# A change to a kernel

A Trainium2 kernel in raw Bass. Each change is traced through the code before it is run; then its result is given, and at the end why.

## The inputs

From the reference program:

~~~python
kernel_name = 'mk_recurrent_d1_jaxref_r8_d548a4'
~~~

The reference program's inputs, by name, type and shape:

~~~text
L0_attn_X: float32 [4, 1024, 128]
L0_attn_Wq: float32 [128, 1024]
L0_attn_Wk: float32 [128, 1024]
L0_attn_Wv: float32 [128, 1024]
L0_attn_Wpost: float32 [1024, 128]
L0_ffn_weight: float32 [128, 128]
L0_ffn_bias: float32 [128]
~~~

## The kernel

This version passes the check below.

~~~python
from contextlib import ExitStack
import concourse.bass as bass
from concourse import mybir
def gated_attention_kernel(nc, x, wq, wk, wv, wpost, ffn_w, ffn_b, ident_in, neg_eye_in, out):
    F32, F32R = mybir.dt.float32, mybir.dt.float32r
    ALU, ACT, AX = mybir.AluOpType, mybir.ActivationFunctionType, mybir.AxisListType
    P = 128
    B, S, D = x.shape
    HD = wq.shape[1]
    DH = 64
    HP = HD // (2 * DH)
    NP = B * HP
    NT = B * S // P
    KT = S // P
    HALF = 512
    NS = 2 * NP
    QT = HALF // P
    NB = S // P
    QBK = 4
    LN_EPS, Q_EPS, Q_MAX, QB = 1e-5, 1e-30, 7.5, 32
    xn_d = nc.dram_tensor("xn_scratch", (NT, P, D), F32, kind="Internal").ap()
    gate_d = nc.dram_tensor("gate_scratch", (NT, P, D), F32, kind="Internal").ap()
    att_d = nc.dram_tensor("att_scratch", (NP, P, S), F32, kind="Internal").ap()
    x_t = x.rearrange("b (t p) d -> p (b t) d", p=P)
    out_t = out.rearrange("b (t p) d -> p (b t) d", p=P)
    xn_t = xn_d.rearrange("t p d -> p t d")
    gate_t = gate_d.rearrange("t p d -> p t d")
    def extras(s, r):
        n, half = s // 2, s % 2
        spots = [[], [], [], [], []]
        if half == 0:
            if n + 1 < NP:
                spots[0].append(("qk"[r], n + 1, 0))
                spots[3].append(("qk"[r], n + 1, 1))
            if r == 0 and s > 0:
                spots[4].append(("den", s - 1))
            if r == 1 and n > 0:
                spots[4].append(("turn_x", n - 1))
        elif r == 0:
            if n + 1 < NP:
                spots[0].append(("v", n + 1, 0))
                spots[3].append(("v", n + 1, 1))
            spots[2].append(("den", s - 1))
            if n > 0:
                spots[4].append(("ffn", n - 1))
        else:
            if n == 0:
                spots[0].append(("w",))
            if n % HP in (4, 5) and n // HP + 1 < B:
                spots[0].append(("x", n // HP + 1, n % HP - 4))
            spots[2].append(("quant", n))
        if r == 1 and s + 1 < NS:
            spots[4].append(("turn", s + 1))
        return spots
    FILLS = [("v", 0, 0), ("v", 0, 1), ("turn", 0)]
    for s in range(NS):
        for r in (0, 1):
            for part in extras(s, r):
                FILLS += part
    FILLS += [("den", NS - 1), ("turn_x", NP - 1), ("ffn", NP - 1)]
    number = {use: i for i, use in enumerate(FILLS)}
    fill_number = {use: i for i, use in enumerate(u for u in FILLS if u[0] != "quant")}
    own = [slice(0, DH), slice(DH, P)]
    halves = (slice(0, HALF), slice(HALF, S))
    with ExitStack() as ctx:
        sb = lambda n, s, d=F32: ctx.enter_context(nc.sbuf_tensor(n, s, d))
        sem = lambda n: ctx.enter_context(nc.semaphore(n))
        w_q, w_k, w_v = (sb(f"w_{n}", [P, HD]) for n in "qkv")
        xT = [sb(f"xTs{b}", [P, S]) for b in range(B)]
        q_hi, q_lo, k_hi, k_lo = ([sb(f"{n}{z}", [P, S], F32R) for z in (0, 1)] for n in ("q_hi", "q_lo", "k_hi", "k_lo"))
        max_rows = [sb(f"max_rows{z}", [P, HALF], F32R) for z in (0, 1)]
        ones_r = sb("ones_r", [P, P], F32R)
        vals = [sb(f"vals{z}", [P, KT, P]) for z in (0, 1)]
        probs = [sb(f"probs{k}", [P, 2, HALF]) for k in range(KT)]
        prob_sum = [sb(f"prob_sum{z}", [P, 2, HALF]) for z in (0, 1)]
        raw = [sb(f"raw{z}", [P, HALF]) for z in (0, 1)]
        inv = [sb(f"inv_sum{z}", [P, HALF]) for z in (0, 1)]
        att = [sb(f"att{z}", [P, HALF]) for z in (0, 1)]
        half_maxes = sb("half_maxes", [P, 2, QT, 2])
        maxes = sb("maxes", [P, 2, DH])
        ident = sb("ident2", [P, P])
        ones = sb("ones", [P, DH])
        neg_eye = sb("neg_eye", [P, QT])
        x_in = sb("x_in", [P, NB, D])
        squares = sb("squares", [P, NB, D])
        xn = [sb(f"xn{b}", [P, NB, D]) for b in range(B)]
        stats = sb("stats", [P, 5, B, NB])
        ffn_in = sb("ffn_in", [P, D])
        exponent = sb("exponent", [P, 1])
        quant = [sb(f"quant{z}", [P, D]) for z in (0, 1)]
        tmp = [sb(f"quant_tmp{k}", [P, D]) for k in (0, 1)]
        blk_max, blk_inv = sb("blk_max", [P, NT + 1, QBK]), sb("blk_inv", [P, NT + 1, QBK])
        ffn_wq = sb("ffn_wq", [P, D])
        ffn_wT = sb("ffn_wT", [P, D])
        quant_T = sb("quant_T", [P, D])
        bias = sb("bias", [P, D])
        gate = [sb(f"gate{z}", [P, D]) for z in (0, 1)]
        scores = [ctx.enter_context(nc.psum_tensor(f"scores{u}", [P, 2, HALF], F32)) for u in (0, 1)]
        acc = ctx.enter_context(nc.psum_tensor("acc", [P, HALF], F32))
        peaks = ctx.enter_context(nc.psum_tensor("peaks", [P, 2, HALF], F32))
        extra = ctx.enter_context(nc.psum_tensor("extra", [P, HALF], F32))
        x_loaded, ident_loaded, consts_loaded = sem("x_loaded"), sem("ident_loaded"), sem("consts_loaded")
        ffn_w_loaded = sem("ffn_w_loaded")
        wq_loaded, wk_loaded, wv_loaded = sem("wq_loaded"), sem("wk_loaded"), sem("wv_loaded")
        ln_step, squared, centred = sem("ln_step"), sem("squared"), sem("centred")
        var_ready, root_ready, xn_ready, ln_saved = sem("var_ready"), sem("root_ready"), sem("xn_ready"), sem("ln_saved")
        xT_ready = sem("xT_ready")
        blocks_step, quant_step, w_quantised = sem("blocks_step"), sem("quant_step"), sem("w_quantised")
        gate_stored = [sem(f"gate_stored{z}") for z in (0, 1)]
        consts_set = sem("consts_set")
        first_filled = sem("first_filled")
        extra_filled, extra_read = sem("extra_filled"), sem("extra_read")
        peaks_filled, peaks_read = sem("peaks_filled"), sem("peaks_read")
        maxima_ready = sem("maxima_ready")
        highs_ready, lows_ready = sem("highs_ready"), sem("lows_ready")
        scores_ready, probs_ready, probs_summed = sem("scores_ready"), sem("probs_ready"), sem("probs_summed")
        pv_done, acc_read = sem("pv_done"), sem("acc_read")
        inverted, normalised = sem("inverted"), sem("normalised")
        stored = [sem(f"stored{z}") for z in (0, 1)]
        block = ctx.enter_context(nc.Block())
        N_SET = 4
        first = {("x", 0, 0): scores[0][:, 0, :], ("x", 0, 1): scores[0][:, 1, :],
                 ("q", 0, 0): scores[1][:, 0, :], ("q", 0, 1): scores[1][:, 1, :],
                 ("k", 0, 0): acc[:, :], ("k", 0, 1): extra[:, :]}
        FIRST = list(first)
        def above(eng, s, value):
            if value > 0:
                eng.wait_ge(s, value)
        def is_filled(eng, use):
            if use in first:
                eng.wait_ge(first_filled, FIRST.index(use) + 1)
            else:
                eng.wait_ge(extra_filled, fill_number[use] + 1)
        def bank(use):
            return first.get(use, extra[:, :])
        def is_read(eng, use):
            eng.wait_ge(extra_read, number[use] + 1)
        @block.sync
        def _(sp):
            def load_x(b):
                sp.dma_start(x_in[:, :, :], x[b].rearrange("(t p) d -> p t d", p=P)).then_inc(x_loaded, 16)
            def save_xn(b):
                sp.wait_ge(xn_ready, b + 1)
                sp.dma_start(xn_d[b * NB:(b + 1) * NB, :, :].rearrange("t p d -> p t d"), xn[b][:, :, :]).then_inc(ln_saved, 16)
            load_x(0)
            sp.dma_start(ffn_in[:, :], ffn_w).then_inc(ffn_w_loaded, 16)
            sp.dma_start(ident[:, :], ident_in).then_inc(ident_loaded, 16)
            sp.dma_start(w_q[:, :], wq).then_inc(wq_loaded, 16)
            sp.dma_start(w_k[:, :], wk).then_inc(wk_loaded, 16)
            sp.dma_start(w_v[:, :], wv).then_inc(wv_loaded, 16)
            sp.dma_start(neg_eye[:, :], neg_eye_in).then_inc(consts_loaded, 16)
            sp.dma_start(bias[:, :], ffn_b.rearrange("(a d) -> a d", a=1).broadcast_to([P, D])).then_inc(consts_loaded, 16)
            save_xn(0)
            load_x(1)
            def store_gate(t):
                is_read(sp, ("ffn", t))
                sp.dma_start(gate_d[t, :, :], gate[t % 2][:, :]).then_inc(gate_stored[t % 2], 16)
            def store_att(s):
                sp.wait_ge(normalised, s + 1)
                sp.dma_start(att_d[s // 2, :, halves[s % 2]], att[s % 2][:, :]).then_inc(stored[s % 2], 16)
            for s in range(NS):
                n, half = s // 2, s % 2
                if half == 1 and n % HP == 3 and n // HP + 1 < B:
                    save_xn(n // HP + 1)
                    if n // HP + 2 < B:
                        load_x(n // HP + 2)
                if s > 1:
                    store_att(s - 2)
                if half == 0 and n > 0:
                    store_gate(n - 1)
            store_att(NS - 2)
            store_att(NS - 1)
            store_gate(NP - 1)
            for z in (0, 1):
                sp.wait_ge(stored[z], 16 * NP)
                sp.wait_ge(gate_stored[z], 16 * NP // 2)
            sp.wait_ge(ln_saved, 16 * B)
        @block.tensor
        def _(pe):
            mm = nc.tensor.matmul
            col = [(0, 0), (0, DH)]
            row = [(0, 0), (DH, 0)]
            def fill(use):
                if use in first:
                    return first[use], first_filled
                above(pe, extra_read, number[use])
                return extra[:, :], extra_filled
            def has_xT(b):
                if b == 0:
                    pe.wait_ge(xT_ready, 2)
                else:
                    is_read(pe, ("x", b, 1))
            def project(use):
                name, n, half = use
                z, at = n % 2, (n % HP) * P
                w, filled = fill(use)
                pe.wait_ge(wq_loaded if name == "q" else wk_loaded, 16)
                has_xT(n // HP)
                weights = w_q if name == "q" else w_k
                for h in (0, 1):
                    last = mm(w[own[h], :], weights[:, at + h * DH:at + (h + 1) * DH], xT[n // HP][:, halves[half]],
                              start=True, stop=True, tile_position=col[h])
                last.then_inc(filled, 1)
            def project_v(use):
                _, n, half = use
                at = (n % HP) * P
                w, filled = fill(use)
                pe.wait_ge(wv_loaded, 16)
                has_xT(n // HP)
                for t in range(QT):
                    for h in (0, 1):
                        tokens = half * HALF + t * P + h * DH
                        last = mm(w[own[h], t * P:(t + 1) * P], xT[n // HP][:, tokens:tokens + DH], w_v[:, at:at + P],
                                  start=True, stop=True, tile_position=col[h])
                last.then_inc(filled, 1)
            def transpose_x(use):
                _, b, half = use
                w, filled = fill(use)
                pe.wait_ge(xn_ready, b + 1)
                for t in range(QT):
                    last = nc.tensor.transpose(w[:, t * P:(t + 1) * P], xn[b][:, half * QT + t, :], ident[:, :])
                last.then_inc(filled, 1)
            def sums(use):
                s = use[1]
                w, filled = fill(use)
                pe.wait_ge(probs_summed, 7 * s + 7)
                for h in (0, 1):
                    last = mm(w[own[h], :], ones[:, :], prob_sum[s % 2][:, h, :], start=True, stop=True, tile_position=col[h])
                last.then_inc(filled, 1)
            def turn(use):
                w, filled = fill(use)
                pe.wait_ge(maxima_ready, use[1] + 1)
                for h in (0, 1):
                    last = mm(w[own[h], 0:P], maxes[:, h, :], ident[:, :], start=True, stop=True, tile_position=col[h])
                last.then_inc(filled, 1)
            def turn_square(use, src):
                w, filled = fill(use)
                if use[0] == "w":
                    pe.wait_ge(w_quantised, 1)
                else:
                    is_read(pe, ("quant", use[1]))
                nc.tensor.transpose(w[:, 0:P], src, ident[:, :]).then_inc(filled, 1)
            def ffn(use):
                w, filled = fill(use)
                is_read(pe, ("turn_x", use[1]))
                mm(w[:, 0:D], quant_T[:, :], ffn_wT[:, :], start=True, stop=True).then_inc(filled, 1)
            def run(use):
                kind = use[0]
                if kind in ("q", "k"):
                    project(use)
                elif kind == "v":
                    project_v(use)
                elif kind == "x":
                    transpose_x(use)
                elif kind == "den":
                    sums(use)
                elif kind == "turn":
                    turn(use)
                elif kind == "turn_x":
                    turn_square(use, quant[use[1] % 2][:, :])
                elif kind == "quant":
                    pass
                elif kind == "w":
                    turn_square(use, ffn_wq[:, :])
                else:
                    ffn(use)
            def peak(s, f, h):
                n, z = s // 2, (s // 2) % 2
                t, keys = (s % 2) * QT + f // 2, halves[f % 2]
                if s % 2 == 0 and f == 0:
                    pe.wait_ge(highs_ready, 4 * n + 4)
                above(pe, peaks_read, 16 * s + 2 * f + h - 1)
                mm(peaks[:, h, :], q_hi[z][own[h], t * P:(t + 1) * P], k_hi[z][own[h], keys],
                   start=True, stop=True, tile_position=row[h]).then_inc(peaks_filled, 1)
            def score(s, j):
                z, qs, ks = (s // 2) % 2, halves[s % 2], slice(j * P, (j + 1) * P)
                if s + 1 < NS:
                    peak(s + 1, j, 0)
                if j == 0 and s < 2:
                    pe.wait_ge(lows_ready, 4)
                elif j == 0:
                    is_read(pe, ("k", s // 2, 1))
                above(pe, probs_ready, 8 * s + j - 1)
                w = scores[j % 2]
                for left, right, begins in ((k_hi, q_hi, True), (k_hi, q_lo, False), (k_lo, q_hi, False)):
                    for h in (1, 0):
                        mm(w[:, h, :], left[z][own[h], ks], right[z][own[h], qs], start=begins, stop=False, tile_position=row[h])
                if j == 0:
                    is_read(pe, ("turn", s))
                for h in (1, 0):
                    last = mm(w[:, h, :], ones_r[own[h], :], max_rows[s % 2][own[h], :], start=False, stop=True, tile_position=row[h])
                last.then_inc(scores_ready, 1)
                if s + 1 < NS:
                    peak(s + 1, j, 1)
            def weigh(s, j):
                if j == 0:
                    above(pe, acc_read, s)
                    is_read(pe, ("v", s // 2, 1))
                pe.wait_ge(probs_ready, 8 * s + j + 1)
                for h in (0, 1):
                    last = mm(acc[own[h], :], vals[(s // 2) % 2][:, j, own[h]], probs[j][:, h, :],
                              start=(j == 0), stop=(j == KT - 1), tile_position=col[h])
                last.then_inc(pv_done, 1)
            pe.wait_ge(ident_loaded, 16)
            for half in (0, 1):
                transpose_x(("x", 0, half))
            for name in "qk":
                for half in (0, 1):
                    project((name, 0, half))
            pe.wait_ge(consts_set, N_SET)
            for f in range(8):
                for h in (0, 1):
                    peak(0, f, h)
            for half in (0, 1):
                pe.wait_ge(lows_ready, 4)
                project_v(("v", 0, half))
            turn(("turn", 0))
            for s in range(NS):
                for r in (0, 1):
                    spots = extras(s, r)
                    for i in range(4):
                        score(s, 4 * r + i)
                    for i in range(5):
                        for use in spots[i]:
                            run(use)
                        if i < 4 and r == 1:
                            weigh(s, i)
                        elif i < 4 and s > 0:
                            weigh(s - 1, 4 + i)
            for i in range(4):
                weigh(NS - 1, 4 + i)
            for use in (("den", NS - 1), ("turn_x", NP - 1), ("ffn", NP - 1)):
                run(use)
        @block.scalar
        def _(act):
            sa = nc.scalar
            def square(b):
                act.wait_ge(centred, b + 1)
                sa.activation(squares[:, :, :], x_in[:, :, :], ACT.Square).then_inc(squared, 1)
            def root(b):
                act.wait_ge(var_ready, b + 1)
                sa.activation(stats[:, 2, b, :], stats[:, 1, b, :], ACT.Sqrt).then_inc(root_ready, 1)
            def copy_xT(use):
                _, b, half = use
                is_filled(act, use)
                sa.copy(xT[b][:, halves[half]], bank(use)).then_inc(xT_ready, 1)
            def copy_xT_later(use):
                _, b, half = use
                is_filled(act, use)
                sa.copy(xT[b][:, halves[half]], bank(use)).then_inc(extra_read, 1)
            def high(use):
                name, n, half = use
                is_filled(act, use)
                dst = (q_hi if name == "q" else k_hi)[n % 2]
                sa.copy(dst[:, halves[half]], bank(use)).then_inc(highs_ready, 1)
            def copy_v(use):
                _, n, half = use
                is_filled(act, use)
                sa.copy(vals[n % 2][:, half * QT:(half + 1) * QT, :].rearrange("p t e -> p (t e)"), bank(use)).then_inc(extra_read, 1)
            def copy_sums(s):
                above(act, normalised, s - 1)
                is_filled(act, ("den", s))
                sa.copy(inv[s % 2][:, :], extra[:, :]).then_inc(extra_read, 1)
            def copy_square(use, dst):
                is_filled(act, use)
                sa.copy(dst[:, :], extra[:, 0:P]).then_inc(extra_read, 1)
            def copy_acc(s):
                act.wait_ge(pv_done, 8 * s + 8)
                above(act, normalised, s - 1)
                sa.copy(raw[s % 2][:, :], acc[:, :]).then_inc(acc_read, 1)
            def exps(s, j):
                act.wait_ge(scores_ready, 8 * s + j + 1)
                if s > 0:
                    act.wait_ge(pv_done, 8 * (s - 1) + j + 1)
                    act.wait_ge(probs_summed, 7 * (s - 1) + max(1, j))
                sa.activation(probs[j][:, :, :], scores[j % 2][:, :, :], ACT.Exp, scale=DH ** -0.5).then_inc(probs_ready, 1)
            square(0)
            root(0)
            for half in (0, 1):
                copy_xT(("x", 0, half))
            for name in "qk":
                for half in (0, 1):
                    high((name, 0, half))
            for half in (0, 1):
                copy_v(("v", 0, half))
            for s in range(NS):
                n, half = s // 2, s % 2
                ahead = n + 1 < NP
                later = n // HP + 1
                for r in (0, 1):
                    for j in range(4 * r, 4 * r + 4):
                        exps(s, j)
                    if half == 0:
                        if ahead:
                            high(("qk"[r], n + 1, 0))
                            high(("qk"[r], n + 1, 1))
                        if r == 0 and s > 0:
                            copy_acc(s - 1)
                            copy_sums(s - 1)
                        if r == 0 and n % HP == 2 and later < B:
                            square(later)
                        if r == 1 and n > 0:
                            copy_square(("turn_x", n - 1), quant_T)
                        if r == 1 and n % HP == 2 and later < B:
                            root(later)
                    elif r == 0:
                        if ahead:
                            copy_v(("v", n + 1, 0))
                        copy_sums(s - 1)
                        if ahead:
                            copy_v(("v", n + 1, 1))
                        copy_acc(s - 1)
                    else:
                        if n == 0:
                            copy_square(("w",), ffn_wT)
                        if n % HP in (4, 5) and later < B:
                            copy_xT_later(("x", later, n % HP - 4))
            copy_acc(NS - 1)
            copy_sums(NS - 1)
            copy_square(("turn_x", NP - 1), quant_T)
        @block.gpsimd
        def _(pool):
            gp = nc.gpsimd
            gp.memset(ones[:, :], 1.0).then_inc(consts_set, 1)
            gp.memset(ones_r[:, :].bitcast(F32), 1.0).then_inc(consts_set, 1)
            gp.memset(maxes[:, :, :], 0.0).then_inc(consts_set, 1)
            gp.memset(exponent[:, :].bitcast(mybir.dt.int32), 0x7F800000).then_inc(consts_set, 1)
            def normalise(s):
                pool.wait_ge(inverted, 4 * s + 4)
                pool.wait_ge(acc_read, s + 1)
                above(pool, stored[s % 2], 16 * (s // 2))
                gp.tensor_tensor(att[s % 2][:, :], raw[s % 2][:, :], inv[s % 2][:, :], ALU.mult).then_inc(normalised, 1)
            for s in range(NS):
                for j in range(1, KT):
                    pool.wait_ge(probs_ready, 8 * s + j + 1)
                    if j == 1 and s > 1:
                        is_filled(pool, ("den", s - 2))
                    if j > 1:
                        pool.wait_ge(probs_summed, 7 * s + j - 1)
                    before = probs[0] if j == 1 else prob_sum[s % 2]
                    gp.tensor_tensor(prob_sum[s % 2][:, :, :], before[:, :, :], probs[j][:, :, :], ALU.add).then_inc(probs_summed, 1)
                    if j == 5 and s > 1:
                        normalise(s - 2)
            normalise(NS - 2)
            normalise(NS - 1)
        @block.vector
        def _(dve):
            v = nc.vector
            n_steps = [0]
            def chained(ins):
                n_steps[0] += 1
                ins.then_inc(ln_step, 1)
                dve.wait_ge(ln_step, n_steps[0])
            wide = lambda a: a.unsqueeze(2).broadcast_to([P, NB, D])
            def centre(b):
                mean = stats[:, 0, b, :]
                dve.wait_ge(x_loaded, 16 * b + 16)
                chained(v.tensor_reduce(mean, x_in[:, :, :], AX.X, ALU.add))
                chained(v.tensor_scalar(mean, mean, 1.0 / D, None, ALU.mult))
                v.tensor_tensor(x_in[:, :, :], x_in[:, :, :], wide(mean), ALU.subtract).then_inc(centred, 1)
            def variance(b):
                var = stats[:, 1, b, :]
                dve.wait_ge(squared, b + 1)
                chained(v.tensor_reduce(var, squares[:, :, :], AX.X, ALU.add))
                v.tensor_scalar(var, var, 1.0 / D, LN_EPS, ALU.mult, ALU.add).then_inc(var_ready, 1)
            def scale_rows(b):
                var, root, r, t = (stats[:, k, b, :] for k in (1, 2, 3, 4))
                dve.wait_ge(root_ready, b + 1)
                chained(v.reciprocal(r, root))
                chained(v.tensor_tensor(t, r, r, ALU.mult))
                chained(v.tensor_tensor(t, t, var, ALU.mult))
                chained(v.tensor_scalar(t, t, -0.5, 1.5, ALU.mult, ALU.add))
                chained(v.tensor_tensor(r, r, t, ALU.mult))
                v.tensor_tensor(xn[b][:, :, :], x_in[:, :, :], wide(r), ALU.mult).then_inc(xn_ready, 1)
            n_blocks = [0]
            def block_step(ins):
                n_blocks[0] += 1
                ins.then_inc(blocks_step, 1)
                dve.wait_ge(blocks_step, n_blocks[0])
            def blocks(b):
                dve.wait_ge(xn_ready, b + 1)
                ts = slice(b * NB, (b + 1) * NB)
                block_step(v.tensor_reduce(blk_max[:, ts, :].rearrange("p t c -> p (t c)"),
                                           xn[b][:, :, :].rearrange("p t (c q) -> p (t c) q", q=QB), AX.X, ALU.max,
                                           apply_absolute_value=True))
                block_step(v.tensor_scalar(blk_max[:, ts, :], blk_max[:, ts, :], 1.0 / Q_MAX, Q_EPS, ALU.mult, ALU.max))
                block_step(v.reciprocal(blk_inv[:, ts, :], blk_max[:, ts, :]))
            def blocks_w():
                dve.wait_ge(ffn_w_loaded, 16)
                block_step(v.tensor_reduce(blk_max[:, NT, :], ffn_in[:, :].rearrange("p (c q) -> p c q", q=QB), AX.X, ALU.max,
                                           apply_absolute_value=True))
                block_step(v.tensor_scalar(blk_max[:, NT, :], blk_max[:, NT, :], 1.0 / Q_MAX, Q_EPS, ALU.mult, ALU.max))
                block_step(v.reciprocal(blk_inv[:, NT, :], blk_max[:, NT, :]))
            def quantise(before, part, src, dst, q, g, tile, done_sem):
                blocked = lambda a: a.rearrange("p (c q) -> p c q", q=QB)
                spread = lambda a: a[:, tile, :].unsqueeze(2).broadcast_to([P, QBK, QB])
                word = lambda a: a.bitcast(mybir.dt.int32)
                done = [before + 5 * part]
                def step(ins):
                    ins.then_inc(quant_step, 1)
                    done[0] = done[0] + 1
                    dve.wait_ge(quant_step, done[0])
                h, f = (t[:, :] for t in tmp)
                BIG = 1.5 * 2.0 ** 24
                if part == 0:
                    step(v.tensor_tensor(blocked(q), blocked(src), spread(blk_inv), ALU.mult))
                    step(v.tensor_tensor(word(g), word(q), word(exponent[:, :]).broadcast_to([P, D]), ALU.bitwise_and))
                    step(v.tensor_scalar(h, g, 1.0, 0.0625, ALU.max, ALU.mult))
                    step(v.scalar_tensor_tensor(g, h, BIG, q, ALU.mult, ALU.add))
                    step(v.scalar_tensor_tensor(f, h, -BIG, g, ALU.mult, ALU.add))
                else:
                    step(v.tensor_tensor(q, q, f, ALU.subtract))
                    step(v.tensor_tensor(q, q, h, ALU.add))
                    step(v.scalar_tensor_tensor(q, q, 0.0, h, ALU.is_le, ALU.mult))
                    step(v.scalar_tensor_tensor(g, q, -2.0, f, ALU.mult, ALU.add))
                    v.tensor_tensor(blocked(dst), blocked(g), spread(blk_max), ALU.mult).then_inc(done_sem, 1)
            def quantise_tile(t, part):
                if part == 0:
                    dve.wait_ge(extra_read, number["quant", t])
                quantise(9 * (t + 1), part, xn[t // NB][:, t % NB, :], quant[t % 2][:, :], extra[:, 2 * P:3 * P], extra[:, 3 * P:4 * P],
                         t, extra_read)
            def gate_argument(t):
                is_filled(dve, ("ffn", t))
                above(dve, gate_stored[t % 2], 16 * (t // 2))
                v.tensor_tensor(gate[t % 2][:, :], extra[:, 0:D], bias[:, :], ALU.add).then_inc(extra_read, 1)
            def low(use):
                name, n, half = use
                z, cols = n % 2, halves[half]
                dve.wait_ge(highs_ready, 4 * n + 2 * "qk".index(name) + half + 1)
                hi, lo = (q_hi, q_lo) if name == "q" else (k_hi, k_lo)
                v.tensor_tensor(lo[z][:, cols], bank(use), hi[z][:, cols], ALU.subtract
                                ).then_inc(lows_ready if use in first else extra_read, 1)
            def reduce_peaks(s, f):
                for h in (0, 1):
                    dve.wait_ge(peaks_filled, 16 * s + 2 * f + h + 1)
                    v.tensor_reduce(half_maxes[:, h, f // 2, f % 2:f % 2 + 1], peaks[:, h, :], AX.X, ALU.max).then_inc(peaks_read, 1)
            def join_maxima(s):
                dve.wait_ge(peaks_read, 16 * s + 16)
                v.tensor_reduce(maxes[:, :, 0:QT], half_maxes[:, :, :, :], AX.X, ALU.max).then_inc(maxima_ready, 1)
            def spread_rows(s):
                is_filled(dve, ("turn", s))
                v.tensor_tensor(max_rows[s % 2][:, :].rearrange("r (k p) -> r k p", k=QT),
                                extra[:, 0:P].unsqueeze(1).broadcast_to([P, QT, P]),
                                neg_eye[:, :].unsqueeze(2).broadcast_to([P, QT, P]), ALU.mult).then_inc(extra_read, 1)
            def invert(s, c):
                if c == 0:
                    is_read(dve, ("den", s))
                cols = slice(c * P, (c + 1) * P)
                v.reciprocal(inv[s % 2][:, cols], inv[s % 2][:, cols]).then_inc(inverted, 1)
            blocks_w()
            dve.wait_ge(consts_set, N_SET)
            for part in (0, 1):
                quantise(0, part, ffn_in[:, :], ffn_wq[:, :], ffn_wT[:, :], quant_T[:, :], NT, w_quantised)
            centre(0)
            variance(0)
            scale_rows(0)
            blocks(0)
            for name in "qk":
                for half in (0, 1):
                    low((name, 0, half))
            dve.wait_ge(consts_set, N_SET)
            for f in range(8):
                reduce_peaks(0, f)
            join_maxima(0)
            dve.wait_ge(consts_loaded, 32)
            spread_rows(0)
            for s in range(NS):
                n, half = s // 2, s % 2
                next_step, ahead, later = s + 1 < NS, n + 1 < NP, n // HP + 1
                even = half == 0 and ahead
                for r in (0, 1):
                    if next_step:
                        for f in range(4 * r, 4 * r + 4):
                            reduce_peaks(s + 1, f)
                        if r == 1:
                            join_maxima(s + 1)
                    if even:
                        low(("qk"[r], n + 1, 0))
                    if half == 0 and s > 1:
                        invert(s - 2, 2 * r)
                    if even:
                        low(("qk"[r], n + 1, 1))
                    if half == 0 and s > 1:
                        invert(s - 2, 2 * r + 1)
                    if half == 1 and r == 0 and s > 1:
                        for c in range(4):
                            invert(s - 2, c)
                    if half == 1 and r == 0 and n > 0:
                        gate_argument(n - 1)
                    if half == 1 and r == 1:
                        quantise_tile(n, 0)
                        quantise_tile(n, 1)
                    if half == 0 and n % HP == 2 and later < B:
                        if r == 0:
                            centre(later)
                        if r == 1:
                            variance(later)
                    if half == 1 and n % HP == 2 and later < B:
                        if r == 0:
                            scale_rows(later)
                        if r == 1:
                            blocks(later)
                    if r == 1 and next_step:
                        spread_rows(s + 1)
            for s in (NS - 2, NS - 1):
                for c in range(4):
                    invert(s, c)
            gate_argument(NP - 1)
    with ExitStack() as ctx:
        sb = lambda n, s, d=F32: ctx.enter_context(nc.sbuf_tensor(n, s, d))
        sem = lambda n: ctx.enter_context(nc.semaphore(n))
        TC = HALF // P
        NC = NT // TC
        NL = 4
        HL = HP // NL
        assert S == 2 * HALF
        att_in = [sb(f"att_in{z}", [P, HP, HALF]) for z in (0, 1)]
        gel = [sb(f"gelu{z}", [P, HP, HALF]) for z in (0, 1)]
        wp = sb("wp", [P, HP, D])
        gate_in, gate_out = sb("gate_in", [P, NT, D]), sb("gate_out", [P, NT, D])
        xs, xns, os = ([sb(f"{n}{z}", [P, TC, D]) for z in (0, 1)] for n in ("x_res", "xn_res", "res"))
        pp = [ctx.enter_context(nc.psum_tensor(f"post{z}", [P, HALF], F32)) for z in (0, 1)]
        wp_loaded, gate_loaded, gate_done = sem("wp_loaded"), sem("gate_loaded"), sem("gate_done")
        att_loaded = [[sem(f"att_loaded{z}{k}") for k in range(NL)] for z in (0, 1)]
        rest_loaded = [sem(f"rest_loaded{z}") for z in (0, 1)]
        gelu_done, post_done, result_done = sem("gelu_done"), sem("post_done"), sem("result_done")
        res_step = sem("res_step")
        written = [sem(f"written{z}") for z in (0, 1)]
        block = ctx.enter_context(nc.Block())
        @block.sync
        def _(sp):
            sp.dma_start(gate_in[:, :, :], gate_t).then_inc(gate_loaded, 16)
            for c in range(NC):
                z, i = c % 2, c // 2
                for k in range(NL):
                    if c > 1:
                        sp.wait_ge(gelu_done, c * NL + (k + 1 - 2 * NL))
                    sp.dma_start(att_in[z][:, k * HL:(k + 1) * HL, :],
                                 att_d[i * HP + k * HL:i * HP + (k + 1) * HL, :, z * HALF:(z + 1) * HALF].rearrange("h p s -> p h s")
                                 ).then_inc(att_loaded[z][k], 16)
                if c == 0:
                    sp.dma_start(wp[:, :, :], wpost.rearrange("(h p) d -> p h d", p=P)).then_inc(wp_loaded, 16)
                if c > 1:
                    sp.wait_ge(result_done, c - 1)
                for dst, src in ((xs, x_t), (xns, xn_t)):
                    sp.dma_start(dst[z][:, :, :], src[:, c * TC:(c + 1) * TC, :]).then_inc(rest_loaded[z], 16)
        @block.scalar
        def _(act):
            act.wait_ge(gate_loaded, 16)
            nc.scalar.activation(gate_out[:, :, :], gate_in[:, :, :], ACT.Silu).then_inc(gate_done, 1)
            for c in range(NC):
                z, i = c % 2, c // 2
                if c > 1:
                    act.wait_ge(post_done, c - 1)
                for k in range(NL):
                    act.wait_ge(att_loaded[z][k], i * 16 + 16)
                    hs = slice(k * HL, (k + 1) * HL)
                    nc.scalar.activation(gel[z][:, hs, :], att_in[z][:, hs, :], ACT.Gelu).then_inc(gelu_done, 1)
        @block.tensor
        def _(pe):
            pe.wait_ge(wp_loaded, 16)
            for c in range(NC):
                z = c % 2
                pe.wait_ge(gelu_done, c * NL + NL)
                if c > 1:
                    pe.wait_ge(result_done, c - 1)
                for t in range(TC):
                    for h in range(HP):
                        last = nc.tensor.matmul(pp[z][:, t * D:(t + 1) * D], gel[z][:, h, t * P:(t + 1) * P], wp[:, h, :],
                                                start=(h == 0), stop=(h == HP - 1))
                last.then_inc(post_done, 1)
        @block.vector
        def _(dve):
            v = nc.vector
            dve.wait_ge(gate_done, 1)
            for c in range(NC):
                z, i = c % 2, c // 2
                dve.wait_ge(post_done, c + 1)
                dve.wait_ge(rest_loaded[z], i * 32 + 32)
                if c > 1:
                    dve.wait_ge(written[z], i * 16)
                o = os[z][:, :, :]
                v.tensor_tensor(o, pp[z][:, :].rearrange("p (t d) -> p t d", d=D), xns[z][:, :, :], ALU.add).then_inc(res_step, 1)
                dve.wait_ge(res_step, c * 2 + 1)
                v.tensor_tensor(o, o, gate_out[:, c * TC:(c + 1) * TC, :], ALU.mult).then_inc(res_step, 1)
                dve.wait_ge(res_step, c * 2 + 2)
                v.tensor_tensor(o, o, xs[z][:, :, :], ALU.add).then_inc(result_done, 1)
        @block.gpsimd
        def _(pool):
            for c in range(NC):
                z = c % 2
                pool.wait_ge(result_done, c + 1)
                pool.dma_start(out_t[:, c * TC:(c + 1) * TC, :], os[z][:, :, :]).then_inc(written[z], 16)
            for z in (0, 1):
                pool.wait_ge(written[z], 16 * NC // 2)
_INS = ["L0_attn_X", "L0_attn_Wq", "L0_attn_Wk", "L0_attn_Wv", "L0_attn_Wpost", "L0_ffn_weight", "L0_ffn_bias"]
def kernel(**inputs):
    import numpy as np
    import concourse.bacc as bacc
    from concourse.bass_utils import run_bass_kernel_spmd
    nc = bacc.Bacc("TRN2", target_bir_lowering=False, num_devices=1)
    arrays, args = {}, []
    def add(name, a):
        arrays[name] = a
        args.append(nc.dram_tensor(name, a.shape, mybir.dt.from_np(a.dtype), kind="ExternalInput").ap())
    for name in _INS:
        add(f"in_{name}", np.ascontiguousarray(inputs[name]))
    add("identity", np.eye(128, dtype=np.float32))
    add("neg_identity", -np.tile(np.eye(64, 4, dtype=np.float32), (2, 1)))
    out = nc.dram_tensor("out_dram", inputs["L0_attn_X"].shape, mybir.dt.float32, kind="ExternalOutput").ap()
    gated_attention_kernel(nc, *args, out)
    r = run_bass_kernel_spmd(nc, [arrays], core_ids=[0])
    return r.results[0]["out_dram"]
~~~

## The check

Each version is built for the chip and then run in the instruction-level simulator with its race detector on. The run must end, and the outputs must be finite and agree with the reference within bounds. A version can fail by a data race, a semaphore race, a deadlock, NaN or inf, wrong values, a read of memory that it has not written, or a refusal by the build. The simulator fills memory that was never written with NaN and refuses most reads of bytes that still belong to an earlier tile.

## Change 1, to the kernel above

~~~diff
--- before.py
+++ after.py
@@ -31,24 +31,24 @@
         if half == 0:
             if n + 1 < NP:
                 spots[0].append(("qk"[r], n + 1, 0))
-                spots[3].append(("qk"[r], n + 1, 1))
+                spots[2].append(("qk"[r], n + 1, 1))
             if r == 0 and s > 0:
                 spots[4].append(("den", s - 1))
-            if r == 1 and n > 0:
-                spots[4].append(("turn_x", n - 1))
         elif r == 0:
             if n + 1 < NP:
                 spots[0].append(("v", n + 1, 0))
-                spots[3].append(("v", n + 1, 1))
+            if n > 0:
+                spots[1].append(("turn_x", n - 1))
             spots[2].append(("den", s - 1))
-            if n > 0:
-                spots[4].append(("ffn", n - 1))
+            if n + 1 < NP:
+                spots[4].append(("v", n + 1, 1))
         else:
             if n == 0:
                 spots[0].append(("w",))
             if n % HP in (4, 5) and n // HP + 1 < B:
                 spots[0].append(("x", n // HP + 1, n % HP - 4))
-            spots[2].append(("quant", n))
+            if n > 0:
+                spots[2].append(("ffn", n - 1))
         if r == 1 and s + 1 < NS:
             spots[4].append(("turn", s + 1))
         return spots
@@ -59,7 +59,8 @@
                 FILLS += part
     FILLS += [("den", NS - 1), ("turn_x", NP - 1), ("ffn", NP - 1)]
     number = {use: i for i, use in enumerate(FILLS)}
-    fill_number = {use: i for i, use in enumerate(u for u in FILLS if u[0] != "quant")}
+    last_wide = {n: max(number[use] for use in FILLS if use in (("v", n + 1, 1), ("den", 2 * n), ("x", n // HP + 1, n % HP - 4)))
+                 for n in range(NP)}
     own = [slice(0, DH), slice(DH, P)]
     halves = (slice(0, HALF), slice(HALF, S))
     with ExitStack() as ctx:
@@ -105,7 +106,7 @@
         ln_step, squared, centred = sem("ln_step"), sem("squared"), sem("centred")
         var_ready, root_ready, xn_ready, ln_saved = sem("var_ready"), sem("root_ready"), sem("xn_ready"), sem("ln_saved")
         xT_ready = sem("xT_ready")
-        blocks_step, quant_step, w_quantised = sem("blocks_step"), sem("quant_step"), sem("w_quantised")
+        blocks_step, quant_step, w_quantised, quantised = sem("blocks_step"), sem("quant_step"), sem("w_quantised"), sem("quantised")
         gate_stored = [sem(f"gate_stored{z}") for z in (0, 1)]
         consts_set = sem("consts_set")
         first_filled = sem("first_filled")
@@ -130,7 +131,7 @@
             if use in first:
                 eng.wait_ge(first_filled, FIRST.index(use) + 1)
             else:
-                eng.wait_ge(extra_filled, fill_number[use] + 1)
+                eng.wait_ge(extra_filled, number[use] + 1)
         def bank(use):
             return first.get(use, extra[:, :])
         def is_read(eng, use):
@@ -194,6 +195,8 @@
                 name, n, half = use
                 z, at = n % 2, (n % HP) * P
                 w, filled = fill(use)
+                if n > 0 and name == "q" and half == 0:
+                    above(pe, quantised, n - 1)
                 pe.wait_ge(wq_loaded if name == "q" else wk_loaded, 16)
                 has_xT(n // HP)
                 weights = w_q if name == "q" else w_k
@@ -238,7 +241,7 @@
                 if use[0] == "w":
                     pe.wait_ge(w_quantised, 1)
                 else:
-                    is_read(pe, ("quant", use[1]))
+                    pe.wait_ge(quantised, use[1] + 1)
                 nc.tensor.transpose(w[:, 0:P], src, ident[:, :]).then_inc(filled, 1)
             def ffn(use):
                 w, filled = fill(use)
@@ -258,8 +261,6 @@
                     turn(use)
                 elif kind == "turn_x":
                     turn_square(use, quant[use[1] % 2][:, :])
-                elif kind == "quant":
-                    pass
                 elif kind == "w":
                     turn_square(use, ffn_wq[:, :])
                 else:
@@ -399,13 +400,13 @@
                             copy_sums(s - 1)
                         if r == 0 and n % HP == 2 and later < B:
                             square(later)
-                        if r == 1 and n > 0:
-                            copy_square(("turn_x", n - 1), quant_T)
                         if r == 1 and n % HP == 2 and later < B:
                             root(later)
                     elif r == 0:
                         if ahead:
                             copy_v(("v", n + 1, 0))
+                        if n > 0:
+                            copy_square(("turn_x", n - 1), quant_T)
                         copy_sums(s - 1)
                         if ahead:
                             copy_v(("v", n + 1, 1))
@@ -439,7 +440,7 @@
                         pool.wait_ge(probs_summed, 7 * s + j - 1)
                     before = probs[0] if j == 1 else prob_sum[s % 2]
                     gp.tensor_tensor(prob_sum[s % 2][:, :, :], before[:, :, :], probs[j][:, :, :], ALU.add).then_inc(probs_summed, 1)
-                    if j == 5 and s > 1:
+                    if j == 7 and s > 1:
                         normalise(s - 2)
             normalise(NS - 2)
             normalise(NS - 1)
@@ -516,9 +517,9 @@
                     v.tensor_tensor(blocked(dst), blocked(g), spread(blk_max), ALU.mult).then_inc(done_sem, 1)
             def quantise_tile(t, part):
                 if part == 0:
-                    dve.wait_ge(extra_read, number["quant", t])
+                    dve.wait_ge(extra_read, last_wide[t] + 1)
                 quantise(9 * (t + 1), part, xn[t // NB][:, t % NB, :], quant[t % 2][:, :], extra[:, 2 * P:3 * P], extra[:, 3 * P:4 * P],
-                         t, extra_read)
+                         t, quantised)
             def gate_argument(t):
                 is_filled(dve, ("ffn", t))
                 above(dve, gate_stored[t % 2], 16 * (t // 2))
@@ -585,11 +586,11 @@
                     if half == 1 and r == 0 and s > 1:
                         for c in range(4):
                             invert(s - 2, c)
-                    if half == 1 and r == 0 and n > 0:
-                        gate_argument(n - 1)
                     if half == 1 and r == 1:
                         quantise_tile(n, 0)
                         quantise_tile(n, 1)
+                    if half == 1 and r == 1 and n > 0:
+                        gate_argument(n - 1)
                     if half == 0 and n % HP == 2 and later < B:
                         if r == 0:
                             centre(later)
~~~

### Trace

1. The hunks in order.
- `extras`: the second q/k half moves from spot 3 to spot 2. `turn_x` moves to step 2n+1, r=0, spot 1. `("v",n+1,1)` moves to spot 4. `ffn` moves to r=1, spot 2. The `quant` use is removed. All of these use the bank `extra`.
- `fill_number` goes and `last_wide` is added.
- A semaphore `quantised` is added.
- `is_filled` now uses `number`.
- `project` gets `above(pe, quantised, n - 1)` on the first q half.
- `turn_square` waits on `quantised`.
- The `quant` branch of `run` goes.
- ACT copies `turn_x` in step 2n+1, r=0, after the first v.
- Pool runs `normalise(s - 2)` at j=7.
- `quantise_tile` waits on `last_wide[t] + 1` and increments `quantised`.
- `gate_argument(n-1)` moves behind the quantisation.

2. Shapes. `x_in[P, NB, D]` with `NB = S // P`, `assert S == 2 * HALF` and `KT = 8` give S=1024. `ffn_w` is square and D=128. `NT` tiles are indexed by pair n, so HP=8. `extra` is [128, 512] fp32, which is 2048 bytes per partition: exactly one PSUM bank. No SBUF is added, only one semaphore.

3. Counts. Every remaining use in `FILLS` is filled once by PE and increments `extra_read` once: `low` for q/k, `copy_v`, `copy_sums`, `copy_square`, `copy_xT_later`, `spread_rows` and `gate_argument`. Each `fill` waits `above(pe, extra_read, number[use])`, so increments cannot arrive out of order. With `quant` gone, filled counts equal `number + 1`. For t=0, FILLS starts v0, v1, turn0, q(1,0), q(1,1), k(1,0), k(1,1), turn1, v(1,0), den0, v(1,1), w, turn2. These are numbers 0 to 12. `last_wide[0]` is 10, so the wait is for 11. For n=NP-1 only `den` remains and the `max` is not empty. The counts hold.

4. Can a wide fill overwrite live scratch? Scratch is `extra[:, 2 * P:3 * P]` and `extra[:, 3 * P:4 * P]`. After tile 0, the next wide fill is q(2,0), which waits `quantised >= 1`. In the middle, q(m,0) waits m-1, which covers tile m-2. At the end there is no q(NP,0), and `den(2NP-3)` is wide. It waits for `turn(2NP-2)` to be read by `spread_rows`, which stands behind tile NP-2 on the DVE queue, and that queue is strict FIFO. `den(NS-1)` waits for `ffn(NP-2)`, read by `gate_argument` behind tile NP-1. No byte overlap with a wide fill was found.

5. Do other engines stay off the bank during quantisation? Before, `quant` held a place in the sequence: its wait was on `number["quant", t]`, and the next fill needed its increment. Now, at s=1, r=1, DVE passes `dve.wait_ge(extra_read, last_wide[t] + 1)` at 11. PE's `("w",)` fill has number 11 and waits for the same value 11. Its other wait, `w_quantised >= 1`, was met at the start.
- PE then issues `nc.tensor.transpose(w[:, 0:P], src, ident[:, :])` into `extra[:, 0:128]`.
- DVE issues `v.tensor_tensor(blocked(q), blocked(src), spread(blk_inv), ALU.mult)` into `extra[:, 256:384]`, then writes `extra[:, 384:512]` and reads both.
Is there an edge between the two? The tile increments only `quant_step` and `quantised`, and the transpose waits on neither. DVE does not wait for `extra_filled` of w. Neither is ordered before the other.

6. Columns 0:128 and 256:512 are disjoint bytes but share one bank and all four quadrants. The Trainium skill's page "PSUM — Partial Sum Buffer" says that two engines on one bank and quadrant at the same time raise `PSUM_COLLISION`, disjoint columns included, and that guarding must go by bank and quadrant, not by address. ACT's `copy_square(("w",), ffn_wT)` reads `extra[:, 0:P]` in the same window, again unordered with the DVE scratch accesses.

7. Does this recur? At s=3, n=1, v(2,1) is last wide and ffn(0) follows. ffn(0) needs v(2,1) read, `turn_x` 0 already read, and nothing from tile 1. PE writes `w[:, 0:D]` while DVE may be inside `quantise_tile(1, ...)`. The same holds for n%8 of 4 or 5, where x is last wide if `n // HP + 1 < B`. The last trip, n=NP-1, has ffn(NP-2) after `den`. `turn(s+1)` is safe for n>0, where it waits for ffn's read; for n=0 it waits only for w's read, and `maxima_ready`, for which it also waits, is given by `join_maxima` before the tile. So `turn` at n=0 is not held behind tile 0 either and adds another overlap. For n>0 `gate_argument` stands behind the tile and closes it.

8. Are values harmed by written bits? The fp32 transpose or `start=True` clears bits over the bank, not data, and DVE reads data only. Finite byte values would survive apart from a collision.

9. Deadlock. In step 2n+1, r=0, PE fills v0, turn_x, den, v1, and ACT copies v0, turn_x, sums, v1, then `acc`: the same order. `weigh(s-1,7)` precedes v1 at spot 4, so `copy_acc` is reachable. In r=1, DVE needs v1 or x read. ACT reads x after its four exps, whose peaks DVE has already reduced. PE ffn precedes `gate_argument`, then turn, then `spread_rows`: no cycle.

10. `normalise(s-2)` at j=7: `copy_sums(s-1)` in step s needs `normalised >= s-2`, given by Pool at step s-1, j=7, after all its probabilities. Those do not need step s. `exps(s, 7)` needs only sum 7 of step s-1, issued before that normalise. SP's `store_gate(n-1)` now blocks until step 2n+1, r=1. `normalise(2n-1)` needs the store of 2n-3 and `normalise(2n)` that of 2n-2, both already issued. No hang.

11. Buffers. `quant_T` is rewritten by turn_x(n-1) after ffn(n-2) was read at step 2n-1. `quant[t % 2]` is rewritten at 2t+1, after turn_x(t-2) was taken at 2t-1. `turn_x(n-1)` waits `quantised >= n`. `ffn_wT` is copied at s=1, ahead of ffn(0) at s=3. All close.

12. Weighing. Semaphore counts, wide fills, buffers and progress hold. The one thing lost is the exclusive hold on the bank `extra` during quantisation. It is met first at s=1 between the w transpose (and ACT's copy of it) and DVE's scratch writes, and later with each ffn fill but the last. No semaphore orders these accesses, so the forecast is a PSUM bank conflict. What remains uncertain is whether the detector judges by bank or only by bytes; by bytes alone the version would pass.

Verdict before the run: it fails with a data race (chance of passing: 33 in 100).

### Result

The version failed with a data race.

~~~text
PsumBankConflict: PSUM bank conflict (core 0): DVE WRITE(extra) and the earlier Activation READ(extra) both use PSUM bank 7, partitions 0-31, and nothing orders them: the earlier instruction is Activation instruction #35 and engine DVE is only synchronized with Activation instructions through #32.
Prior Instruction I-10990 : ACT TensorCopy wait:S[extra_filled]>=12 out=[dt.float32@ffn_wT_set:[[128, 128], [1, 128]]] in=[dt.float32@extra_set:[[512, 128], [1, 128]]]  update:S[extra_read]++1
Current Instruction I-15584 : DVE TensorTensor wait:S[extra_read]>=11 out=[dt.float32@extra_set+256:[[512, 128], [1, 128]]] in=[dt.float32@xn0_set:[[1024, 128], [1, 128]], dt.float32@blk_inv_set:[[132, 128], [1, 4], [0, 32]]] op=AluOpType.mult  update:S[quant_step]++1
~~~

## Trying a fix

Steps 5 and 6 found this: ACT's copy into `ffn_wT` (wait 12) and DVE's scratch write at `extra_set+256` (wait 11) share bank 7 unordered. Scratch moves to SBUF, `quant[t % 2]` plus a third `tmp`, which also clears the later ffn overlaps without restoring the turn.

~~~diff
--- before.py
+++ after.py
@@ -90,5 +90,5 @@
         exponent = sb("exponent", [P, 1])
         quant = [sb(f"quant{z}", [P, D]) for z in (0, 1)]
-        tmp = [sb(f"quant_tmp{k}", [P, D]) for k in (0, 1)]
+        tmp = [sb(f"quant_tmp{k}", [P, D]) for k in (0, 1, 2)]
         blk_max, blk_inv = sb("blk_max", [P, NT + 1, QBK]), sb("blk_inv", [P, NT + 1, QBK])
         ffn_wq = sb("ffn_wq", [P, D])
@@ -502,5 +502,5 @@
                     done[0] = done[0] + 1
                     dve.wait_ge(quant_step, done[0])
-                h, f = (t[:, :] for t in tmp)
+                h, f = (t[:, :] for t in tmp[:2])
                 BIG = 1.5 * 2.0 ** 24
                 if part == 0:
@@ -519,5 +519,5 @@
                 if part == 0:
                     dve.wait_ge(extra_read, last_wide[t] + 1)
-                quantise(9 * (t + 1), part, xn[t // NB][:, t % NB, :], quant[t % 2][:, :], extra[:, 2 * P:3 * P], extra[:, 3 * P:4 * P],
+                quantise(9 * (t + 1), part, xn[t // NB][:, t % NB, :], quant[t % 2][:, :], quant[t % 2][:, :], tmp[2][:, :],
                          t, quantised)
             def gate_argument(t):
~~~

Quantisation no longer touches PSUM, so no fill or copy of `extra` can meet it. The kept wait on `last_wide` covers the read of `turn_x` of tile t-2, so writing `quant[t % 2]` from the first operation is ordered; the last operation reads only `tmp[2]`. Step counts stay at nine. One tile adds 512 bytes per partition, which should fit. A second fault hidden behind the bank conflict is the main risk. Chance of passing: 87 in 100.

The patched version passed the check.

The passing run confirms that, with the scratch in SBUF, nothing left in the change conflicts under this check; the patched version was not run on a chip. The patch cures the fault, later ffn and turn overlaps included, and gives up 512 bytes per partition but no overlap. The forecast's "the last operation reads only `tmp[2]`" is false: `spread(blk_max)` is read too. That the old waits are all needed was not tested.

## Why change 1 failed

The rule, in the message and on the Trainium skill's PSUM page, goes by bank and quadrant, not by bytes.

The original kernel was protected by its own `("quant", n)` entry. DVE waited for `number["quant", t]`, so every earlier use had been read. The tile's last operation incremented `extra_read`, and the next fill waited for that.

A chip could be harmed (not run): the PSUM page says overlapping accesses raise `PSUM_COLLISION`, with wrong read data or dropped writes.

The trace in hindsight. The forecast was right. Steps 5 and 6 decided it, and they hold; step 6 named the exact pair. Step 2's HP=8 rests on an inference from tile indexing, not a printed shape. The doubt left in step 12 is settled: the checker judges by bank and partitions. The later overlaps with ffn fills in step 7, and turn at n=0, were not reported by the failing run, which stopped at the first conflict. The no-deadlock reasoning in steps 9 and 10 was not tested by the failing run; the patched version keeps the change's order of uses and ran to its end.

To carry over. When a private semaphore replaces a scratch use's place in a shared PSUM bank's read sequence, check that every access by another engine to the same bank and quadrants, even to disjoint columns, is still ordered either before or after the scratch accesses, or move the scratch out of the bank.
